# A change to a kernel

A Trainium2 kernel in raw Bass. Each change is traced through the code before it is run; then its result is given, and at the end why.

## The inputs

The reference program's inputs, by name, type and shape:

~~~text
x: float32 [32, 100, 128]
ctx_1024: float32 [32, 1444, 128]
mask_BxS2_bf1: bool [32, 1444]
g_xattn: float32 [2]
g_ffn: float32 [2]
L0_xattn_Wq1: float32 [128, 128]
L0_xattn_Wk1: float32 [128, 128]
L0_xattn_Wv1: float32 [128, 128]
L0_xattn_Wq2: float32 [128, 128]
L0_xattn_Wk2: float32 [128, 128]
L0_xattn_Wv2: float32 [128, 128]
L0_xattn_fc1_w: float32 [128, 128]
L0_xattn_fc1_b: float32 [128]
L0_xattn_fc2_w: float32 [128, 128]
L0_xattn_fc2_b: float32 [128]
L0_xattn_ln1_g: float32 [128]
L0_xattn_ln1_b: float32 [128]
L0_xattn_ln2_g: float32 [128]
L0_xattn_ln2_b: float32 [128]
L0_xattn_ln3_g: float32 [128]
L0_xattn_ln3_b: float32 [128]
L0_ffn_w_gate: float32 [512, 128]
L0_ffn_w_up: float32 [512, 128]
L0_ffn_w_down: float32 [128, 512]
L1_xattn_Wq: float32 [128, 128]
L1_xattn_bq: float32 [128]
L1_xattn_Wk: float32 [128, 128]
L1_xattn_bk: float32 [128]
L1_xattn_Wv: float32 [128, 128]
L1_xattn_bv: float32 [128]
L1_xattn_Wo: float32 [128, 128]
L1_xattn_bo: float32 [128]
L1_ffn_Wq: float32 [128, 128]
L1_ffn_bq: float32 [128]
L1_ffn_Wk: float32 [128, 128]
L1_ffn_bk: float32 [128]
L1_ffn_Wv: float32 [128, 128]
L1_ffn_bv: float32 [128]
L1_ffn_Wo: float32 [128, 128]
L1_ffn_bo: float32 [128]
L1_ffn_gW: float32 [128, 8]
L1_ffn_gb: float32 [8]
L1_ffn_W1: float32 [8, 128, 256]
L1_ffn_b1: float32 [8, 256]
L1_ffn_W2: float32 [8, 256, 128]
L1_ffn_b2: float32 [8, 128]
L1_ffn_ln1_g: float32 [128]
L1_ffn_ln1_b: float32 [128]
L1_ffn_ln2_g: float32 [128]
L1_ffn_ln2_b: float32 [128]
~~~

## The kernel

This version passes the check below. Parts that the changes do not touch are left out, as marked.

~~~python
from contextlib import ExitStack
import concourse.bass as bass
from concourse import mybir
F32 = mybir.dt.float32
F32R = mybir.dt.float32r
BF16 = mybir.dt.bfloat16
U8 = mybir.dt.uint8
U32 = mybir.dt.uint32
ALU = mybir.AluOpType
ACT = mybir.ActivationFunctionType
AX = mybir.AxisListType
D = 128
T = 100
S = 1444
BATCH = 32
GROUP = 4
GROUPS = BATCH // GROUP
TG = GROUP * T
HEADS, HD = 16, 8
HG = 4
HQ = HEADS * T
KT = -(-S // D)
REST = S - (KT - 1) * D
CHUNK = 482
SPAD = 3 * CHUNK
PADK = KT * D
CHUNKS = [(c * CHUNK, min(CHUNK, S - c * CHUNK)) for c in range(3)]
QCH = -(-HQ // D)
PAIRED = 2 * 2 * T
INNER = 512
EXPERTS, FF = 8, 256
# ... lines 32 to 46 left out
PAIRS = BATCH // PAIR
A_NORMS, A_TURNS, UNITS = 6, 5, BATCH // GROUP
# ... lines 49 to 81 left out
attx_psum b2_psum back_psum big_loaded c_chain c_cleared fe_ready fk_psum fk_ready fo_psum fpT_psum fpT_ready fq_psum
fq_ready fs_psum fu_ready fv_psum fv_ready gate_psum gate_used gexp_ready gsub_ready hb_ready kbd_ready moe_h_psum
# ... lines 84 to 92 left out
def build(nc, x, ctxn, ctxt, mask, wpack, cpack, rpack, kpack, w1, w2, b2, wgu, out):
    with ExitStack() as ctx:
        def sb(name, shape, dt=F32):
            return ctx.enter_context(nc.sbuf_tensor(name, shape, dt))
# ... lines 97 to 101 left out
        t.sem = {n: ctx.enter_context(nc.semaphore(n)) for n in SIGNALS}
# ... lines 103 to 105 left out
        t.psum = ctx.enter_context(nc.psum_tensor("psum", [D, 8, 512], F32))
        pen_dram = dram("pen_scratch", [BATCH, S])
        x1 = dram("x1_scratch", [T, BATCH, D])
        h3t = dram("h3t_scratch", [D, BATCH * T])
        att = dram("att_scratch", [D, BATCH * PAIRED])
# ... lines 111 to 123 left out
        t.ident = t.K[:, K_ID:K_ID + D]
# ... lines 125 to 131 left out
        def bank(b, rows=D, cols=512, at=0):
            return t.psum[0:rows, b, at:at + cols]
        def tok_bank(b):
            return t.psum[0:T, b, :].rearrange("p (j d) -> p j d", j=GROUP)
        def ts_(j, n=T):
            return slice(j * n, (j + 1) * n)
# ... lines 138 to 146 left out
        t.w, t.col, t.row, t.bank, t.tok_bank, t.ts_, t.linker = w, col, row, bank, tok_bank, ts_, linker
# ... lines 148 to 151 left out
def setup(nc, t, mask, wpack, cpack, rpack, kpack, b2, wgu, pen_dram):
    with ExitStack() as ctx:
        sem, wscale = t.sem, t.wscale
        WRAW = ctx.enter_context(nc.sbuf_tensor("WRAW", [D, 3 * INNER], F32))
        WTMP = ctx.enter_context(nc.sbuf_tensor("WTMP", [D, 3 * INNER], F32))
        MB = ctx.enter_context(nc.sbuf_tensor("MB0", [BATCH, S], U8))
        PEN = ctx.enter_context(nc.sbuf_tensor("PEN", [BATCH, S], F32))
        PENR = ctx.enter_context(nc.sbuf_tensor("PENR", [BATCH, S], F32R))
        any_key = ctx.enter_context(nc.sbuf_tensor("any_key", [BATCH, 1], F32))
# ... lines 161 to 174 left out
        def _(act):
# ... lines 176 to 180 left out
            for n in range(2):
                act.wait_ge(sem["m_turn_psum"], n + 1)
                nc.scalar.copy(t.M12[:, t.ts_(n, D)], t.bank(n, D, D))
# ... lines 184 to 213 left out
def stage_a(nc, t, x, ctxn, ctxt, x1, h3t):
    with ExitStack() as ctx:
        def sb(name, shape, dt=F32):
            return ctx.enter_context(nc.sbuf_tensor("a_" + name, shape, dt))
        psum, K, wscale, tanhs, ident = t.psum, t.K, t.wscale, t.tanhs, t.ident
        w, col, row, bank, tok_bank = t.w, t.col, t.row, t.bank, t.tok_bank
# ... lines 220 to 222 left out
        sem = {n: nc.alloc_semaphore(name=n) for n in A_SIGNALS}
# ... lines 224 to 231 left out
        CN = sb("CN", [D, 3, KT, D])
        P = sb("P", [D, 2 * SPAD + 2 * KT * T])
# ... lines 234 to 242 left out
        AQ = sb("AQ", [T, 2, INNER])
        AQT = sb("AQT", [D, 2, TG], BF16)
# ... lines 245 to 252 left out
        rsum = sb("rsum", [T, BATCH])
# ... lines 254 to 263 left out
        PJ = P[0:T, 0:2 * SPAD].rearrange("p (m k) -> p m k", m=2)
        PTA = P[:, 2 * SPAD:].rearrange("p (m k t) -> p m k t", m=2, k=KT)
        RT1 = P[:, 0:2 * TG].rearrange("p (m c) -> p m c", m=2)
        VS = P[0:T, 2 * TG:2 * TG + 2 * INNER].rearrange("p (m j d) -> p m j d", m=2, j=GROUP)
        E1 = P[0:T, 1824:1824 + 2 * TG].rearrange("p (m j k) -> p m j k", m=2, j=GROUP)
        E1T = P[0:T, 2624:2624 + 2 * TG].rearrange("p (m c) -> p m c", m=2)
# ... lines 270 to 281 left out
        def _(sp):
# ... lines 283 to 290 left out
            for m in range(BATCH):
# ... lines 292 to 343 left out
        def _(act):
# ... lines 345 to 359 left out
            def exponent1(u):
                p = u % 2
                act.wait_ge(sem["sm1_ready"], u + 1)
                for j in range(GROUP):
                    last = nc.scalar.activation(E1[:, p, j, :], E1[:, p, j, :], ACT.Exp, scale=DK_SCALE,
# ... lines 365 to 385 left out
            def probabilities(m):
# ... lines 387 to 389 left out
                nc.scalar.activation(PJ[:, m % 2, :].rearrange("p (c k) -> p c k", c=3),
                                     psum[0:T, 3 * (m % 2):3 * (m % 2) + 3, 0:CHUNK], ACT.Exp,
# ... lines 392 to 404 left out
            for m in range(BATCH):
                keep(m, 0)
                keep(m, 1)
                if m + 1 < BATCH:
# ... lines 409 to 411 left out
                nc.scalar.copy(RT[:, m // GROUP, t.ts_(m % GROUP)], bank(7, D, T, TG)).then_inc(sem["z2T_ready"], 1)
                if m + 1 < BATCH:
# ... lines 414 to 460 left out
        def _(pe):
            mm = nc.tensor.matmul
            def turn(b, src, signal):
                for j in range(GROUP):
                    last = nc.tensor.transpose(bank(b, D, T, j * T), src[:, j, :], ident[0:T, 0:T])
# ... lines 466 to 477 left out
            def project1(u):
# ... lines 479 to 482 left out
                for j in range(GROUP):
                    last = mm(bank(2, T, D, j * D), HT[:, u % 2, t.ts_(j)], w("v1"), start=True, stop=True)
# ... lines 485 to 488 left out
            def turn_weights(u):
# ... lines 490 to 492 left out
                for j in range(GROUP):
                    last = nc.tensor.transpose(bank(5, T, T, j * T), E1[:, u % 2, j, :], ident[0:T, 0:T])
                last.then_inc(sem["e1T_psum"], 1)
            def scores1(u):
# ... lines 497 to 499 left out
                for j in range(GROUP):
                    last = mm(bank(3 + u % 2, T, T, j * T), RT1[:, u % 2, t.ts_(j)], HT[:, u % 2, t.ts_(j)], start=True, stop=True)
                last.then_inc(sem["s1_psum"], 1)
            def weigh1(u):
# ... lines 504 to 507 left out
                for j in range(GROUP):
                    last = mm(bank(6, T, D, j * D), E1T[:, u % 2, t.ts_(j)], VS[:, u % 2, j, :], start=True, stop=True)
# ... lines 510 to 512 left out
            def scores(m):
                u, j = divmod(m, GROUP)
                if m < 2:
                    pe.wait_ge(sem["rT2_ready"], UNITS)
                else:
                    pe.wait_ge(sem["e2_ready"], m - 1)
                pe.wait_ge(ct_loaded[m % 3], (m // 3 + 1) * 16)
                for c in range(3):
                    mm(bank(3 * (m % 2) + c, T, CHUNK), RT[:, u, t.ts_(j)], CT[:, m % 3, c * CHUNK:(c + 1) * CHUNK],
                       start=True, stop=True).then_inc(sem["s2_psum"], 1)
# ... lines 523 to 528 left out
            def weigh(m, first, last):
                for k in range(first, last):
                    rows = D if k < KT - 1 else REST
                    x_ = mm(bank(7, D, T, TG), CN[0:rows, m % 3, k, :], PTA[0:rows, m % 2, k, :],
                            start=(k == 0), stop=(k == KT - 1))
                return x_
            scores(0)
            cut(0)
            for m in range(BATCH):
                if m + 1 < BATCH:
                    scores(m + 1)
                pe.wait_ge(sem["e2_ready"], m + 1)
                for r in range(3):
# ... lines 542 to 545 left out
                    for k in range(4 * r, 4 * r + 4):
                        rows = D if k < KT - 1 else REST
                        x_ = nc.tensor.transpose(bank(6 + r % 2, rows, T, (k % 4) * T), PJ[:, m % 2, k * D:k * D + rows],
                                                 ident[0:T, 0:T])
                    x_.then_inc(sem["pT_psum"], 1)
                pe.wait_ge(cn_loaded[m % 3], (m // 3 + 1) * 32)
                pe.wait_ge(sem["pT_ready"], m * 3 + 2)
                weigh(m, 0, 8)
                if m + 1 < BATCH:
                    cut(m + 1)
                pe.wait_ge(sem["pT_ready"], m * 3 + 3)
                weigh(m, 8, KT).then_inc(sem["z2T_psum"], 1)
            def values2(u):
# ... lines 559 to 561 left out
                for j in range(GROUP):
                    last = mm(bank(1, T, D, j * D), RT[:, u, t.ts_(j)], w("v2"), start=True, stop=True)
# ... lines 564 to 574 left out
            def outer(u):
                pe.wait_ge(sem["f1_ready"], u + 1)
                for j in range(GROUP):
                    last = mm(bank(1, T, D, j * D), HT2[:, u % 2, t.ts_(j)], w("fc2"), start=True, stop=True)
# ... lines 579 to 588 left out
            def gate_up(j):
                def step(u):
# ... lines 591 to 596 left out
                    mm(bank(b, T), HQT[:, u % 2, t.ts_(j)], t.wq_int[:, 0:INNER], start=True, stop=True)
                    mm(bank(b + 1, T), HQT[:, u % 2, t.ts_(j)], t.wq_int[:, INNER:2 * INNER], start=True, stop=True)\
                        .then_inc(sem["gu_psum"], 1)
                return step
            def down(j):
                def step(u):
# ... lines 603 to 606 left out
                    for c in range(4):
                        x_ = nc.tensor.transpose(bank(3, D, T, c * T), AQ[:, m % 2, c * D:(c + 1) * D], ident[0:T, 0:T])
                    x_.then_inc(sem["aqT_psum"], 1)
# ... lines 610 to 612 left out
                    for c in range(4):
                        x_ = mm(bank(2, T, D, j * D), AQT[:, m % 2, t.ts_(c)],
                                t.wq_int[:, 2 * INNER + c * D:2 * INNER + (c + 1) * D], start=(c == 0), stop=(c == 3))
                    x_.then_inc(sem["down_psum"], 1)
# ... lines 617 to 623 left out
        def _(dve):
# ... lines 625 to 672 left out
            for m in range(BATCH):
# ... lines 674 to 767 left out
    after = not last or j + 2 < GROUP
# ... lines 769 to 792 left out
def stage_b(nc, t, ctxt, mask, pen_dram, h3t, att):
    with ExitStack() as ctx:
        def sb(name, shape, dt=F32):
            return ctx.enter_context(nc.sbuf_tensor("b_" + name, shape, dt))
        sem, psum, K, W, xbq = t.sem, t.psum, t.K, t.W, t.xbq
        w, col, bank, ts_ = t.w, t.col, t.bank, t.ts_
# ... lines 799 to 908 left out
        def _(pool):
# ... lines 910 to 913 left out
            def spread_tiles(g, j):
                n = g * GROUP + j
                q = ts_(j % GROUP)
# ... lines 917 to 925 left out
            def spread_stacks(g, j):
                n = g * GROUP + j
                q = ts_(j % GROUP)
# ... lines 929 to 933 left out
            def low_keys(g, j):
# ... lines 935 to 938 left out
                pl.tensor_tensor(KL[:, :], KF[:, 0:S], KH[:, j % 2, :].bitcast(F32), ALU.subtract).then_inc(sem["kl_ready"], 1)
# ... lines 940 to 977 left out
        def _(act):
# ... lines 979 to 999 left out
            def exponent(n, kt, a):
                act.wait_ge(sem["st_psum"], n * 2 * KT + (2 * kt + a + 1))
                if a == 0:
                    wait(act, sem["pv_done"], n * KT + (kt - 1))
                nc.scalar.activation(PT[:, kt % 2, 2 * a:2 * a + 2, :], psum[:, 2 * a:2 * a + 2, 0:TG],
                                     ACT.Exp).then_inc(sem["pt_ready"], 1)
# ... lines 1006 to 1008 left out
            def slots(g, first, last):
                for j in range(GROUP):
                    n = g * GROUP + j
                    keys, highs = find(g, j, last, "key"), find(g, j, last, "value")
                    for kt in range(KT):
                        exponent(n, kt, 0)
                        exponent(n, kt, 1)
# ... lines 1016 to 1032 left out
            gather(BATCH)
        @block.tensor
        def _(pe):
            mm = nc.tensor.matmul
            pe.wait_ge(sem["b_cleared"], 2)
            def job(at, ahead, g, j, kind, i):
# ... lines 1039 to 1084 left out
                else:
                    pe.wait_ge(sem["mx_ready"], n + 1)
                    m = nc.tensor.transpose(bank(b, QCH, D), mx[:, 0:QCH], t.ident)
# ... lines 1088 to 1103 left out
            def weigh(g, j, kt):
                n = g * GROUP + j
                pe.wait_ge(sem["pt_ready"], n * 2 * KT + (2 * kt + 2))
                if kt == 0:
                    wait(pe, sem["att_free"], n)
                    pe.wait_ge(sem["v_drained"], 3 * (n + 1))
                for b in range(2):
                    for r in range(4):
                        m = mm(psum[32 * r:32 * r + 32, 6, b * 2 * T:(b + 1) * 2 * T], V[:, j % 2, kt, 4 * b + r, :],
                               PT[:, kt % 2, 2 * b + r // 2, (r % 2) * 2 * T:(r % 2 + 1) * 2 * T],
                               start=(kt == 0 and b == 0), stop=(kt == KT - 1), tile_position=(0, 32 * r),
                               skip_group_check=True)
                m.then_inc(sem["pv_done"], 1)
            def slots(g, first, last):
                for j in range(GROUP):
# ... lines 1119 to 1123 left out
                    for kt in range(KT):
# ... lines 1125 to 1130 left out
                        weigh(g, j, kt)
# ... lines 1132 to 1142 left out
        def _(dve):
# ... lines 1144 to 1149 left out
            def drain(at, ahead, g, j, kind, i):
# ... lines 1151 to 1195 left out
                else:
# ... lines 1197 to 1199 left out
                    v.tensor_tensor(NML[:, :], bank(b, QCH, D), NMH[:, :].bitcast(F32), ALU.subtract)\
# ... lines 1201 to 1209 left out
                if what[2] != "value":
                    drain(i, 0, *what)
            first_links = state["n"]
            state["n"], state["base"] = 0, first_links
            slots(0, True, False)
            assert state["n"] == B_LINKS, state["n"]
            for g in range(1, GROUPS - 1):
                state["n"] = 0
                state["base"] = g * B_LINKS + first_links
                slots(g, False, False)
            state["n"] = 0
            state["base"] = (GROUPS - 1) * B_LINKS + first_links
            slots(GROUPS - 1, False, True)
            drain(END, 0, GROUPS - 1, GROUP + 1, "result", 0)
def stage_c(nc, t, x1, att, w1, w2, out):
    with ExitStack() as ctx:
        def sb(name, shape, dt=F32):
            return ctx.enter_context(nc.sbuf_tensor("c_" + name, shape, dt))
        def places(name, count):
            return [ctx.enter_context(nc.semaphore(f"{name}{p}")) for p in range(count)]
        psum, K, tanhs, ident = t.psum, t.K, t.tanhs, t.ident
        w, col, row, bank, tok_bank = t.w, t.col, t.row, t.bank, t.tok_bank
        sem = {n: ctx.enter_context(nc.semaphore(n)) for n in C_SIGNALS}
        var, rstd_ready, shifted, normed = (places(n, C_NORMS) for n in ("c_var", "c_rstd", "c_shifted", "c_normed"))
        turned, tokT = places("c_turned", C_TURNS), places("c_tokT", C_TURNS)
        loaded, stored = places("c_loaded", 2), places("c_stored", 2)
        XIN = sb("XIN", [T, 2, GROUP, D])
        AIN = sb("AIN", [D, 2, GROUP, PAIRED])
        X = sb("X", [T, UNITS, GROUP, D])
        Y = sb("Y", [T, UNITS, GROUP, D])
        YT = sb("YT", [D, UNITS, TG])
        H = sb("H", [T, 3, GROUP, D])
        HT = sb("HT", [D, TG])
        OT = sb("OT", [D, TG])
        FQ = sb("FQ", [D, 2, TG])
# ... lines 1245 to 1251 stand in the diff
        U2 = sb("U2", [T, 2, GROUP, D])
        U3 = sb("U3", [T, 2, GROUP, D])
        OUT = sb("OUT", [T, 2, GROUP, D])
        HE = sb("HE", [D, 2, 2, TG])
        WT = sb("WT", [EXPERTS, 2, TG])
        W1 = sb("W1", [D, FT * D])
        W2 = sb("W2", [D, FT * D])
        rows = sb("rows", [T, 3, D])
        peak = sb("peak", [T, 2, 8])
        inv = sb("inv", [T, 2, HEADS])
        gt = sb("gt", [T, UNITS, 7, GROUP * EXPERTS])
        gi = sb("gi", [T, 2, GROUP * EXPERTS], U32)
        sm = sb("sm", [T, 2, 2, GROUP])
        stats_ = sb("stats", [T, C_NORMS, 2, GROUP, 6])
        mv = sb("mv", [T, C_NORMS, 2, GROUP, 2])
        ve = sb("ve", [T, C_NORMS, 2, GROUP])
        rs = sb("rs", [T, C_NORMS, 2, GROUP])
        nb = sb("nb", [T, C_NORMS, 2, GROUP])
        half = sb("half", [T, GROUP])
        LAST = UNITS - 1
        SLOTS = 2 * GROUP
        PIECES = UNITS * SLOTS
        block = ctx.enter_context(nc.Block())
        def wide(r):
            return rows[:, r, :].unsqueeze(1).to_broadcast([T, GROUP, D])
        @block.sync
        def _(sp):
            def load(u):
                sp.dma_start(AIN[:, u % 2, :, :].rearrange("p j c -> p (j c)"),
                             att[:, u * GROUP * PAIRED:(u + 1) * GROUP * PAIRED]).then_inc(loaded[u % 2], 16)
                sp.dma_start(XIN[:, u % 2, :, :], x1[:, u * GROUP:(u + 1) * GROUP, :]).then_inc(loaded[u % 2], 16)
            load(0)
            load(1)
            sp.dma_start(W1[:, :], w1).then_inc(sem["big_loaded"], 16)
# ... lines 1286 to 1296 left out
        def _(pool):
# ... lines 1298 to 1313 left out
            def spread(u):
# ... lines 1315 to 1317 left out
                for j in range(GROUP):
                    pl.tensor_tensor(KBD[:, u % 2, j, :].rearrange("p (h k) -> p h k", h=4),
                                     FK[:, u % 2, t.ts_(j)].unsqueeze(1).to_broadcast([D, 4, T]),
# ... lines 1321 to 1356 left out
                leave(u)
        @block.scalar
        def _(act):
            def normalise(k, u, src, dst):
                p = u % 2
                act.wait_ge(shifted[k], u + 1)
                for j in range(GROUP):
                    last = nc.scalar.activation(dst[:, j, :], src[:, j, :], ACT.Identity, scale=rs[:, k, p, j:j + 1],
                                                bias=nb[:, k, p, j:j + 1])
                last.then_inc(normed[k], 1)
            def enter(u):
                if u >= 3:
                    act.wait_ge(sem["r_used"], u - 2)
                normalise(0, u, X[:, u], H[:, u % 3])
            def turned0(u):
                act.wait_ge(turned[0], u + 1)
                if u:
                    act.wait_ge(sem["fv_psum"], u)
                nc.scalar.copy(HT[:, :], bank(7, D, TG)).then_inc(tokT[0], 1)
            def keys(u):
                act.wait_ge(sem["fk_psum"], u + 1)
                if u >= 2:
                    act.wait_ge(sem["kbd_ready"], (u - 1) * GROUP)
                nc.scalar.activation(FK[:, u % 2, :], bank(7, D, TG), ACT.Identity, bias=col("fk")).then_inc(sem["fk_ready"], 1)
            def queries(u):
                act.wait_ge(sem["fq_psum"], u + 1)
                if u >= 2:
                    act.wait_ge(sem["fs_psum"], (u - 1) * SLOTS)
                nc.scalar.activation(FQ[:, u % 2, :], bank(7, D, TG), ACT.Identity, bias=t.xbq[:, 1:2],
                                     scale=DK_SCALE).then_inc(sem["fq_ready"], 1)
            def values(u):
                act.wait_ge(sem["fv_psum"], u + 1)
                if u >= 2:
                    act.wait_ge(sem["fo_psum"], (u - 1) * SLOTS)
                nc.scalar.copy(VS[:, u % 2, :, :, :].rearrange("p j a d -> p (j a) d")[:, :, 0:HD],
# ... lines 1392 to 1398 stand in the diff
                    act.wait_ge(sem["fo_psum"], k - 1)
                nc.scalar.copy(PT[:, k % 2, :, :], psum[0:T, 4:6, 0:TG]).then_inc(sem["fpT_ready"], 1)
            def outputs(m):
                act.wait_ge(sem["fo_psum"], 2 * m + 2)
                if m:
                    act.wait_ge(sem["back_psum"], m)
                nc.scalar.copy(OS[:, :], bank(6, D, TG)).then_inc(sem["os_ready"], 1)
            def turned1(u):
                act.wait_ge(turned[1], u + 1)
                nc.scalar.activation(OT[:, :], bank(7, D, TG), ACT.Identity, bias=col("fv")).then_inc(tokT[1], 1)
            def middle(u):
                normalise(1, u, U2[:, u % 2], Y[:, u])
            def turned2(u):
                act.wait_ge(turned[2], u + 1)
                nc.scalar.copy(YT[:, u, :], bank(7, D, TG)).then_inc(tokT[2], 1)
            def gate_exponent(u):
                act.wait_ge(sem["gsub_ready"], u + 1)
                nc.scalar.activation(gt[:, u, 1, :], gt[:, u, 1, :], ACT.Exp).then_inc(sem["gexp_ready"], 1)
            def weights_turned(u):
                act.wait_ge(sem["wT_psum"], u + 1)
                if u >= 2:
                    act.wait_ge(sem["b2_psum"], u - 1)
                nc.scalar.copy(WT[:, u % 2, :], bank(7, EXPERTS, TG)).then_inc(sem["wT_ready"], 1)
            def rectify(n):
                u, e = divmod(n, EXPERTS)
                for f in range(2):
                    act.wait_ge(sem["moe_h_psum"], 2 * n + f + 1)
                    if f == 0 and n >= 2:
                        act.wait_ge(sem["moe_y_psum"], n - 1)
                    c = CB1 + 2 * e + f
                    nc.scalar.activation(HE[:, n % 2, f, :], bank((2 * n + f) % 4, D, TG), ACT.Relu,
                                         bias=t.C[:, c:c + 1]).then_inc(sem["moe_h_ready"], 1)
            def leave(u):
                if u >= 2:
                    act.wait_ge(stored[u % 2], 16 * (u // 2))
                normalise(2, u, U3[:, u % 2], OUT[:, u % 2])
            enter(0)
            turned0(0)
            keys(0)
# ... lines 1438 to 1443 stand in the diff
                    outputs(k // 2 - 1)
                if s == 3 and b < LAST:
                    enter(b + 1)
# ... lines 1447 to 1454 stand in the diff
                    gate_exponent(b - 2)
                if b < LAST:
                    if s == 3:
                        turned0(b + 1)
                    if s == 4:
                        keys(b + 1)
                    if s == 5:
                        queries(b + 1)
                    if s == 6:
                        values(b + 1)
                if s == 7 and b:
                    turned2(b - 1)
            outputs(BATCH - 1)
            weights_turned(0)
            for n in range(PIECES):
                u, e = divmod(n, EXPERTS)
                rectify(n)
                if n == 0:
                    turned1(LAST)
                if n == 1:
                    gate_exponent(LAST - 1)
                if n == 6:
                    middle(LAST)
                if n == EXPERTS + 1:
                    turned2(LAST)
                if n == EXPERTS + 4:
                    gate_exponent(LAST)
                if e == 2 and u:
                    leave(u - 1)
                if e == 3 and u < LAST:
                    weights_turned(u + 1)
            leave(LAST)
        @block.tensor
        def _(pe):
            mm = nc.tensor.matmul
            def turn(src, signal):
                for j in range(GROUP):
                    last = nc.tensor.transpose(bank(7, D, T, j * T), src[:, j, :], ident[0:T, 0:T])
                last.then_inc(signal, 1)
            def project(b, lhsT, rhs, signal, width=D):
                for j in range(GROUP):
                    last = mm(bank(b, T, width, j * width), lhsT[:, t.ts_(j)], rhs, start=True, stop=True)
                last.then_inc(signal, 1)
            def attended(u):
                pe.wait_ge(loaded[u % 2], 32 * (u // 2 + 1))
                if u:
                    pe.wait_ge(sem["fv_ready"], u)
                    pe.wait_ge(sem["fu_ready"], (u - 1) * GROUP)
                if u >= 3:
                    pe.wait_ge(sem["gate_used"], u - 2)
                for j in range(GROUP):
                    for c in range(4):
                        m = mm(bank(7, T, D, j * D), AIN[:, u % 2, j, t.ts_(c)], w(f"xo{c}"), start=(c == 0), stop=(c == 3))
# ... lines 1508 to 1513 stand in the diff
            def keys(u):
                pe.wait_ge(tokT[0], u + 1)
                if u:
                    pe.wait_ge(sem["fu_ready"], (u - 1) * GROUP + 2)
                mm(bank(7, D, TG), w("fk"), HT[:, :], start=True, stop=True).then_inc(sem["fk_psum"], 1)
            def queries(u):
                pe.wait_ge(sem["fk_ready"], u + 1)
                mm(bank(7, D, TG), w("fq"), HT[:, :], start=True, stop=True).then_inc(sem["fq_psum"], 1)
            def values(u):
                pe.wait_ge(sem["fq_ready"], u + 1)
                if u:
                    pe.wait_ge(sem["fu_ready"], (u - 1) * GROUP + 3)
                project(7, HT, w("fv"), sem["fv_psum"])
            def scores(k):
                m, c = divmod(k, 2)
                u, j = divmod(m, GROUP)
                pe.wait_ge(sem["kbd_ready"], m + 1)
                pe.wait_ge(sem["fq_ready"], u + 1)
                if k >= 2:
                    pe.wait_ge(sem["sub_ready"], k - 1)
                for b in range(2):
                    r = 2 * c + b
                    dims = slice(32 * r, 32 * r + 32)
                    x_ = mm(bank(2 * (k % 2) + b, T, TG), FQ[dims, u % 2, t.ts_(j)], KBD[dims, u % 2, j, :],
                            start=True, stop=True, tile_position=(32 * r, 0))
                x_.then_inc(sem["fs_psum"], 1)
            def turn_pieces(k):
                pe.wait_ge(sem["fe_ready"], k + 1)
# ... lines 1542 to 1548 stand in the diff
                u, j = divmod(m, GROUP)
                pe.wait_ge(sem["fpT_ready"], k + 1)
                pe.wait_ge(sem["fv_ready"], u + 1)
                if m and not c:
                    pe.wait_ge(sem["os_ready"], m)
                for a in range(8):
                    r, q = a % 4, 2 * c + a // 4
                    x_ = mm(psum[32 * r:32 * r + 32, 6, q * T:(q + 1) * T], VS[:, u % 2, j, 8 * c + a, :],
                            PT[:, k % 2, a // 4, t.ts_(r)], start=True, stop=True, tile_position=(0, 32 * r), skip_group_check=True)
                x_.then_inc(sem["fo_psum"], 1)
            def back(m):
                u, j = divmod(m, GROUP)
                pe.wait_ge(sem["os_ready"], m + 1)
                if j == 0:
                    if u:
                        pe.wait_ge(tokT[1], u)
                    else:
                        pe.wait_ge(sem["x_ready"], 2)
                if j == 1:
                    if u < LAST:
                        pe.wait_ge(tokT[0], u + 2)
                    else:
                        pe.wait_ge(sem["r_used"], u)
                if j == 2:
                    pe.wait_ge(sem["fq_ready"], min(u + 2, UNITS))
                if j == 3:
                    if u:
                        pe.wait_ge(tokT[2], u)
                    else:
                        pe.wait_ge(sem["fv_ready"], 2)
                for q in range(4):
                    x_ = nc.tensor.transpose(bank(7, T, D, q * D), OS[:, t.ts_(q)], ident)
                x_.then_inc(sem["back_psum"], 1)
            def turn1(u):
                pe.wait_ge(sem["fu_ready"], (u + 1) * GROUP)
                if u + 2 < UNITS:
                    pe.wait_ge(sem["x_ready"], u + 3)
                elif u < LAST:
                    pe.wait_ge(sem["gate_used"], u)
                else:
                    pe.wait_ge(sem["u_ready"], 1)
                turn(U[:, u % 2], turned[1])
            def outer(u):
                pe.wait_ge(tokT[1], u + 1)
                pe.wait_ge(sem["fu_ready"], min((u + 1) * GROUP + 1, BATCH))
                project(7, OT, w("fo"), sem["wo_psum"])
            def turn2(u):
                pe.wait_ge(sem["y_ready"], u + 1)
                if u + 2 < UNITS:
# ... lines 1598 to 1603 stand in the diff
            def gate(u):
                pe.wait_ge(tokT[2], u + 1)
                pe.wait_ge(sem["fu_ready"], min((u + 2) * GROUP, BATCH))
                project(7, YT[:, u], t.W[:, WGATE:WGATE + EXPERTS], sem["gate_psum"], EXPERTS)
            def turn_weights(u):
                pe.wait_ge(sem["w_ready"], u + 1)
                if u == 0:
                    pe.wait_ge(sem["gate_used"], LAST)
                elif u == 1:
                    pe.wait_ge(sem["r_used"], UNITS)
                elif u == 2:
                    pe.wait_ge(sem["gate_used"], UNITS)
                else:
                    pe.wait_ge(sem["u_ready"], u)
                for j in range(GROUP):
                    x_ = nc.tensor.transpose(bank(7, EXPERTS, T, j * T), gt[:, u, 6, j * EXPERTS:(j + 1) * EXPERTS], ident[0:T, 0:T])
                x_.then_inc(sem["wT_psum"], 1)
            def bias(u):
                pe.wait_ge(sem["wT_ready"], u + 1)
                project(7, WT[:, u % 2], t.B2[:, :], sem["b2_psum"])
            def hidden(n):
                u, e = divmod(n, EXPERTS)
                if e == 0:
                    pe.wait_ge(tokT[2], u + 1)
                for f in range(2):
                    c = 2 * e + f
                    if n >= 2:
                        pe.wait_ge(sem["moe_h_ready"], 2 * n + f - 3)
                    mm(bank((2 * n + f) % 4, D, TG), W1[:, c * D:(c + 1) * D], YT[:, u, :],
                       start=True, stop=True).then_inc(sem["moe_h_psum"], 1)
            def expert(n):
                e = n % EXPERTS
                pe.wait_ge(sem["moe_h_ready"], 2 * n + 2)
                if n >= 2:
                    pe.wait_ge(sem["moe_y_used"], n - 1)
                for j in range(GROUP):
                    for f in range(2):
                        c = 2 * e + f
                        x_ = mm(bank(4 + n % 2, T, D, j * D), HE[:, n % 2, f, t.ts_(j)], W2[:, c * D:(c + 1) * D],
                                start=(f == 0), stop=(f == 1))
                x_.then_inc(sem["moe_y_psum"], 1)
            attended(0)
            turn0(0)
            keys(0)
            queries(0)
# ... lines 1649 to 1661 stand in the diff
                    if s == 0:
                        attended(b + 1)
                    if s == 3:
                        turn0(b + 1)
                    if s == 4:
                        keys(b + 1)
                    if s == 5:
                        queries(b + 1)
                    if s == 6:
                        values(b + 1)
                if b:
                    if s == 1:
                        turn1(b - 1)
                    if s == 2:
# ... lines 1676 to 1682 stand in the diff
            hidden(0)
            turn_weights(0)
            hidden(1)
            bias(0)
            for n in range(PIECES):
                u, e = divmod(n, EXPERTS)
                expert(n)
                if n + 2 < PIECES:
                    hidden(n + 2)
                if n == 0:
                    turn1(LAST)
                if n == 1:
                    outer(LAST)
                if n == EXPERTS + 1:
                    turn2(LAST)
                if n == EXPERTS + 2:
                    gate(LAST)
                if e == 3 and u < LAST:
                    turn_weights(u + 1)
                if e == 5 and u < LAST:
                    bias(u + 1)
        @block.vector
        def _(dve):
            v = nc.vector
            link, state = t.linker(dve, sem["c_chain"])
            ts = v.tensor_scalar
            ts(rows[:, 0, :], t.R[:, RROW["xbo"]:RROW["xbo"] + D], tanhs[:, 1:2], None, ALU.mult)
            ts(rows[:, 1, :], t.R[:, RROW["fln2g"]:RROW["fln2g"] + D], tanhs[:, 3:4], None, ALU.mult)
            ts(rows[:, 2, :], t.R[:, RROW["fln2b"]:RROW["fln2b"] + D], tanhs[:, 3:4], None, ALU.mult).then_inc(sem["c_cleared"], 1)
            def moments(k, u, src):
                p = u % 2
                for j in range(GROUP):
                    last = v.bn_stats(stats_[:, k, p, j, :], src[:, j, :])
                link(last, plain=True)
                for j in range(GROUP):
                    last = v.bn_aggr(mv[:, k, p, j, :], stats_[:, k, p, j, :])
                link(last)
                ts(ve[:, k, p, :], mv[:, k, p, :, 1], EPS, None, ALU.add).then_inc(var[k], 1)
            def shift(k, u):
                p = u % 2
                dve.wait_ge(rstd_ready[k], u + 1)
                v.scalar_tensor_tensor(out=nb[:, k, p, :], in0=mv[:, k, p, :, 0], scalar=-1.0, in1=rs[:, k, p, :],
                                       op0=ALU.mult, op1=ALU.mult).then_inc(shifted[k], 1)
            def enter(u):
                dve.wait_ge(sem["attx_psum"], u + 1)
                dve.wait_ge(sem["xin_ready"], u + 1)
                v.scalar_tensor_tensor(out=X[:, u, :, :], in0=tok_bank(7), scalar=tanhs[:, 1:2], in1=XIN[:, u % 2, :, :],
                                       op0=ALU.mult, op1=ALU.add).then_inc(sem["x_ready"], 1)
                dve.wait_ge(sem["x_ready"], u + 1)
                moments(0, u, X[:, u])
            def subtract(k):
                p = k % 2
# ... lines 1735 to 1744 stand in the diff
                u, j = divmod(m, GROUP)
                dve.wait_ge(sem["back_psum"], m + 1)
                if u >= 2:
                    dve.wait_ge(turned[1], u - 1)
                fo = bank(7, T).rearrange("p (h d) -> p h d", h=HEADS)
                link(v.reciprocal(inv[:, m % 2, :], fo[:, :, HD]))
                v.tensor_tensor(U[:, u % 2, j, :].rearrange("p (h d) -> p h d", h=HEADS), fo[:, :, 0:HD],
                                inv[:, m % 2, :].unsqueeze(2).to_broadcast([T, HEADS, HD]), ALU.mult).then_inc(sem["fu_ready"], 1)
            def residual(u):
                dve.wait_ge(sem["wo_psum"], u + 1)
                dve.wait_ge(sem["hb_ready"], u + 1)
                if u >= 2:
                    dve.wait_ge(normed[1], u - 1)
                v.tensor_tensor(U2[:, u % 2, :, :], tok_bank(7), H[:, u % 3, :, :], ALU.add).then_inc(sem["r_used"], 1)
                dve.wait_ge(sem["r_used"], u + 1)
                moments(1, u, U2[:, u % 2])
            shape = [T, GROUP, EXPERTS]
            def ge(u, a):
                return gt[:, u, a, :].rearrange("p (j e) -> p j e", j=GROUP)
            def gate_first(u):
                dve.wait_ge(sem["gate_psum"], u + 1)
                v.tensor_tensor(ge(u, 0), bank(7, T, 32).rearrange("p (j e) -> p j e", j=GROUP),
                                t.R[:, RGB:RGB + EXPERTS].unsqueeze(1).to_broadcast(shape), ALU.add).then_inc(sem["gate_used"], 1)
                dve.wait_ge(sem["gate_used"], u + 1)
                link(v.tensor_reduce(sm[:, u % 2, 0, :], ge(u, 0), AX.X, ALU.max))
                v.tensor_tensor(ge(u, 1), ge(u, 0), sm[:, u % 2, 0, :].unsqueeze(2).to_broadcast(shape), ALU.subtract)\
                    .then_inc(sem["gsub_ready"], 1)
            def gate_top(u):
                dve.wait_ge(sem["gexp_ready"], u + 1)
                link(v.tensor_reduce(sm[:, u % 2, 1, :], ge(u, 1), AX.X, ALU.add))
                link(v.reciprocal(sm[:, u % 2, 1, :], sm[:, u % 2, 1, :]))
                link(v.tensor_tensor(ge(u, 0), ge(u, 1), sm[:, u % 2, 1, :].unsqueeze(2).to_broadcast(shape), ALU.mult), plain=True)
                for j in range(GROUP):
                    last = v.max(gt[:, u, 3, j * EXPERTS:(j + 1) * EXPERTS], gt[:, u, 0, j * EXPERTS:(j + 1) * EXPERTS])
                link(last, plain=True)
            def gate_place(u):
                for j in range(GROUP):
                    cols = slice(j * EXPERTS, (j + 1) * EXPERTS)
                    last = v.max_index(gi[:, u % 2, cols], gt[:, u, 3, cols], gt[:, u, 0, cols])
                link(last)
                link(v.tensor_copy(gt[:, u, 4, :], gi[:, u % 2, :]))
            def gate_weights(u):
                iota = K[0:T, K_IOTA:K_IOTA + EXPERTS].unsqueeze(1).to_broadcast(shape)
                for n, dst in ((0, 2), (1, 5)):
                    last = v.tensor_tensor(ge(u, dst), iota, ge(u, 4)[:, :, n:n + 1].to_broadcast(shape), ALU.is_equal)
                link(last)
                for n, dst in ((0, 2), (1, 5)):
                    last = v.tensor_tensor(ge(u, dst), ge(u, dst), ge(u, 3)[:, :, n:n + 1].to_broadcast(shape), ALU.mult)
                link(last)
                v.tensor_tensor(gt[:, u, 6, :], gt[:, u, 2, :], gt[:, u, 5, :], ALU.add).then_inc(sem["w_ready"], 1)
            def first(u):
                dve.wait_ge(sem["b2_psum"], u + 1)
                if u >= 2:
                    dve.wait_ge(normed[2], u - 1)
                v.tensor_tensor(U3[:, u % 2, :, :], tok_bank(7), Y[:, u, :, :], ALU.add).then_inc(sem["u_ready"], 1)
                dve.wait_ge(sem["u_ready"], u + 1)
            def add(n):
                u, e = divmod(n, EXPERTS)
                dve.wait_ge(sem["moe_y_psum"], n + 1)
                for j in range(GROUP):
                    last = v.scalar_tensor_tensor(out=U3[:, u % 2, j, :], in0=tok_bank(4 + n % 2)[:, j, :],
                                                  scalar=gt[:, u, 6, j * EXPERTS + e:j * EXPERTS + e + 1], in1=U3[:, u % 2, j, :],
                                                  op0=ALU.mult, op1=ALU.add)
                last.then_inc(sem["moe_y_used"], 1)
                dve.wait_ge(sem["moe_y_used"], n + 1)
# ... lines 1810 to 1815 stand in the diff
                    divide(k // 2 - 1)
                if s == 0 and b >= 2:
# ... lines 1818 to 1825 stand in the diff
                    if s == 6:
                        gate_place(b - 2)
                    if s == 7:
                        gate_weights(b - 2)
                if b < LAST:
                    if s == 1:
                        enter(b + 1)
                    if s == 2:
                        shift(0, b + 1)
                if b and s == 3:
                    residual(b - 1)
            divide(BATCH - 1)
            gate_first(LAST - 1)
            for n in range(PIECES):
                u, e = divmod(n, EXPERTS)
                if e == 0:
                    first(u)
                add(n)
                if n == 2:
                    residual(LAST)
                if n == 3:
                    gate_top(LAST - 1)
                    gate_place(LAST - 1)
                    gate_weights(LAST - 1)
                if n == 4:
                    shift(1, LAST)
                if n == EXPERTS + 3:
                    gate_first(LAST)
                if n == EXPERTS + 5:
                    gate_top(LAST)
                    gate_place(LAST)
                    gate_weights(LAST)
                if e == 1 and u:
                    shift(2, u - 1)
                if e == EXPERTS - 1:
                    moments(2, u, U3[:, u % 2])
            shift(2, LAST)
def kernel(**inputs):
# ... lines 1864 to 1939 left out
    out = nc.dram_tensor("out_tokens", [T, BATCH, D], F32, kind="ExternalOutput").ap()
# ... lines 1941 to 1943 left out
~~~

## The check

Each version is built for the chip and then run in the instruction-level simulator with its race detector on. The run must end, and the outputs must be finite and agree with the reference within bounds. A version can fail by a data race, a semaphore race, a deadlock, NaN or inf, wrong values, a read of memory that it has not written, or a refusal by the build. The simulator fills memory that was never written with NaN and refuses most reads of bytes that still belong to an earlier tile. The race detector takes semaphore waits and drains, with what follows from them, as order. Queue order serves between TensorE's matmuls and transposes, except in the row-tile case below; on another engine it does not order a compute instruction's write after an earlier compute instruction's read, whatever the distance. It also counts as data races, when nothing orders them, two engines on one PSUM bank and 32-partition quadrant, reads included; two matmuls from different row tiles of one tiling mode into one bank and quadrant; and two Pool instructions in which different Q7 cores both read or both write the same 16 partitions, the cores being counted from each operand's start partition. A wait on an engine's compute instruction covers its earlier compute instructions. Most reads of SBUF or PSUM bytes last written under another tensor's name are refused, padding included.

## Change 1, to the kernel above

~~~diff
--- before.py
+++ after.py
@@ -1245,7 +1245,7 @@
         FK = sb("FK", [D, 2, TG])
         KBD = sb("KBD", [D, 2, GROUP, TG])
         VS = sb("VS", [T, 2, GROUP, HEADS, 32])
-        P = sb("P", [T, 2, HQ // 2])
+        P = sb("P", [T, 3, HQ // 2])
         PT = sb("PT", [T, 2, 2, TG])
         OS = sb("OS", [D, TG])
         U = sb("U", [T, 2, GROUP, D])
@@ -1392,7 +1392,7 @@
                                bank(7, T).rearrange("p (a d) -> p a d", d=HD)).then_inc(sem["fv_ready"], 1)
             def exponent(k):
                 act.wait_ge(sem["sub_ready"], k + 1)
-                nc.scalar.activation(P[:, k % 2, :], P[:, k % 2, :], ACT.Exp).then_inc(sem["fe_ready"], 1)
+                nc.scalar.activation(P[:, k % 3, :], P[:, k % 3, :], ACT.Exp).then_inc(sem["fe_ready"], 1)
             def keep(k):
                 act.wait_ge(sem["fpT_psum"], k + 1)
                 if k >= 2:
@@ -1438,6 +1438,7 @@
             queries(0)
             values(0)
             exponent(0)
+            exponent(1)
             for k in range(PIECES):
                 b, s = divmod(k, SLOTS)
                 if s % 2 == 0 and k:
@@ -1447,8 +1448,8 @@
                 if s == 5 and b:
                     middle(b - 1)
                 keep(k)
-                if k + 1 < PIECES:
-                    exponent(k + 1)
+                if k + 2 < PIECES:
+                    exponent(k + 2)
                 if s == 1 and b:
                     turned1(b - 1)
                 if s == 1 and b >= 2:
@@ -1508,6 +1509,8 @@
                 m.then_inc(sem["attx_psum"], 1)
             def turn0(u):
                 pe.wait_ge(normed[0], u + 1)
+                if u:
+                    pe.wait_ge(sem["fu_ready"], (u - 1) * GROUP + 1)
                 if u >= 2:
                     pe.wait_ge(sem["r_used"], u - 1)
                 turn(H[:, u % 3], turned[0])
@@ -1542,7 +1545,7 @@
                 if k:
                     pe.wait_ge(sem["fpT_ready"], k)
                 for a in range(8):
-                    x_ = nc.tensor.transpose(bank(4 + a // 4, T, T, (a % 4) * T), P[:, k % 2, t.ts_(a)], ident[0:T, 0:T])
+                    x_ = nc.tensor.transpose(bank(4 + a // 4, T, T, (a % 4) * T), P[:, k % 3, t.ts_(a)], ident[0:T, 0:T])
                 x_.then_inc(sem["fpT_psum"], 1)
             def weigh(k):
                 m, c = divmod(k, 2)
@@ -1598,6 +1601,7 @@
                     pe.wait_ge(sem["fv_ready"], u + 3)
                 elif u < LAST:
                     pe.wait_ge(sem["r_used"], u + 1)
+                    pe.wait_ge(sem["fu_ready"], BATCH - 1)
                 else:
                     pe.wait_ge(sem["u_ready"], 2)
                 turn(Y[:, u], turned[2])
@@ -1649,13 +1653,12 @@
             values(0)
             scores(0)
             scores(1)
+            scores(2)
             for k in range(PIECES):
                 b, s = divmod(k, SLOTS)
-                if k + 2 < PIECES:
-                    scores(k + 2)
+                turn_pieces(k)
                 if s % 2 == 0 and k:
                     back(k // 2 - 1)
-                turn_pieces(k)
                 if s == 0 and b >= 2:
                     gate(b - 2)
                 if b < LAST:
@@ -1676,7 +1679,12 @@
                         outer(b - 1)
                     if s == 7:
                         turn2(b - 1)
-                weigh(k)
+                if s == 5:
+                    weigh(k)
+                if k + 3 < PIECES:
+                    scores(k + 3)
+                if s != 5:
+                    weigh(k)
             pe.wait_ge(sem["big_loaded"], 32)
             back(BATCH - 1)
             gate(LAST - 1)
@@ -1735,10 +1743,10 @@
                 dve.wait_ge(sem["fs_psum"], k + 1)
                 sc = psum[0:T, 2 * p:2 * p + 2, 0:TG].rearrange("p b (h k) -> p b h k", h=4)
                 link(v.tensor_reduce(peak[:, p, :], sc, AX.X, ALU.max))
-                if k >= 2:
-                    dve.wait_ge(sem["fpT_psum"], k - 1)
+                if k >= 3:
+                    dve.wait_ge(sem["fpT_psum"], k - 2)
                 for b in range(2):
-                    last = v.tensor_tensor(P[:, p, b * TG:(b + 1) * TG].rearrange("p (h k) -> p h k", h=4), sc[:, b, :, :],
+                    last = v.tensor_tensor(P[:, k % 3, b * TG:(b + 1) * TG].rearrange("p (h k) -> p h k", h=4), sc[:, b, :, :],
                                            peak[:, p, 4 * b:4 * b + 4].unsqueeze(2).to_broadcast([T, 4, T]), ALU.subtract)
                 last.then_inc(sem["sub_ready"], 1)
             def divide(m):
@@ -1810,6 +1818,7 @@
             enter(0)
             shift(0, 0)
             subtract(0)
+            subtract(1)
             for k in range(PIECES):
                 b, s = divmod(k, SLOTS)
                 if s % 2 == 0 and k:
@@ -1818,8 +1827,8 @@
                     gate_first(b - 2)
                 if s == 5 and b:
                     shift(1, b - 1)
-                if k + 1 < PIECES:
-                    subtract(k + 1)
+                if k + 2 < PIECES:
+                    subtract(k + 2)
                 if b >= 2:
                     if s == 4:
                         gate_top(b - 2)
~~~

### Trace

1. Hunks in order.
- `P` goes from 2 to 3 slots of HQ//2 = 800 floats, so 3200 more bytes per partition.
- ACT `exponent` works in place on `P[:, k % 3, :]`. `exponent(1)` joins the prologue, and the loop issues `exponent(k + 2)`.
- PE `turn0(u)` gains a wait `fu_ready >= (u-1)*4+1` for u >= 1.
- `turn_pieces` reads `P[:, k % 3]` into banks 4 and 5.
- `turn2` for u = 6 gains `fu_ready >= 31`.
- The PE loop adds `scores(2)` to the prologue and puts `turn_pieces(k)` first. `scores(k + 3)` comes late: after `weigh(k)` at s = 5, before it otherwise.
- DVE `subtract(k)` writes `P[:, k % 3]` after `fpT_psum >= k-2` when k >= 3. `subtract(1)` joins the prologue, and the loop issues `subtract(k + 2)`.

2. Slots of `P`. `subtract(3)` writes slot 0 after `fpT_psum >= 1`, which is `turn_pieces(0)`. `subtract(30)` writes slot 0 after count 28, which is `turn_pieces(27)`, also slot 0. `subtract(63)` writes slot 0 after count 61, which is `turn_pieces(60)`. The PE read followed `exponent(k-3)` through `fe_ready`, so ACT's in-place write is covered too. `exponent(k)` waits `sub_ready >= k+1`, and `turn_pieces(k)` waits `fe_ready >= k+1`. Slots 1 and 2 are first written by `subtract(1)` and `subtract(2)`. Every read uses the writer's index, so no NaN enters here.

3. Does `peak[:, p, :]`, still two slots, suffer a write after a read on DVE? `subtract(k)` waits `fs_psum >= k+1`. `scores(k)` itself waited `sub_ready >= k-1`, which is `subtract(k-2)` complete. For k = 2 that is `sub_ready >= 1`. The reuse is ordered through PE, not by DVE queue order.

4. Score banks. `scores(k)` writes banks 2*(k%2) and the next one.
- Prologue `scores(2)` goes to banks 0 and 1 after `sub_ready >= 1`.
- At k = 30, `scores(33)` goes to banks 2 and 3 after `sub_ready >= 32`, which is `subtract(31)`.
- At k = 60, `scores(63)` waits `sub_ready >= 62`, which is `subtract(61)`.
- Row tiles: r = 2c+b with c = k%2, so a given bank always gets the same row tile, and running one piece further ahead mixes none.

5. Banks 4, 5 and 6. `turn_pieces(k)` waits `fpT_ready >= k`, which is `keep(k-1)`, before rewriting banks 4 and 5. `weigh(k)` waits `fpT_ready >= k+1`, and for even k > 0 `os_ready >= m`. `keep(k)` waits `fo_psum >= k-1` before rewriting `PT[k%2]`. These guards do not depend on where `scores` stands.

6. Bank 7 is where old protection may have come from the moved `scores(k+2)`. Readers are traced through a unit b.
- s = 0: `back(4b-1)` waits `tokT[2] >= b-1`, the reader of the preceding `turn2(b-2)`; for b = 1 it waits `fv_ready >= 2`. `gate(b-2)` waits `fu_ready >= 4b`. `attended(b+1)` waits `fu_ready >= 4b` and, for b >= 2, `gate_used >= b-1`.
- s = 1: `turn1(b-1)` waits `x_ready >= b+2`; at b = 7 it waits `gate_used >= 6`.
- s = 2: `back(4b)` waits `tokT[1] >= b`, or `x_ready >= 2` at b = 0. `outer(b-1)` waits `fu_ready >= 4b+1`.
- s = 3: `turn0(b+1)` waits `r_used >= b` when b >= 1. At b = 0 there is no `outer`, so the last reader is `divide(0)`; the new `fu_ready >= 1` covers it.

7. Rest of the unit.
- s = 4: `back(4b+1)` waits `tokT[0] >= b+2`, or at b = 7 `r_used >= 7`. `keys(b+1)` waits `fu_ready >= 4b+2`.
- s = 5: `queries` waits `fk_ready`.
- s = 6: `back(4b+2)` waits `fq_ready >= b+2`, and `values` waits `fu_ready >= 4b+3`.
- s = 7: `turn2(b-1)` waits `fv_ready >= b+2`. At b = 7 there is no `values`; the last reader is `divide(30)`, and the new `fu_ready >= 31` covers it.

8. Suspicion: at b = 7, s = 6, `back(30)` has, beside `os_ready >= 31`, only `fq_ready >= 8`, long met, while `divide(29)` last read bank 7. The moved `turn_pieces(62)` stands before it and waits `fe_ready >= 63`. `exponent(62)` waited `sub_ready >= 63`. `subtract(62)` is issued in DVE trip 60 after `divide(29)`, and a wait on it covers its earlier instructions. The hazard closes through ACT. `back(31)` after the loop waits `tokT[2] >= 7`, the reader of `turn2(6)`.

9. Same-engine reuse of `inv[:, m % 2, :]`. `back(m)` at trip 2m+2 follows `turn_pieces(2m+2)`, hence `subtract(2m+2)` in DVE trip 2m, after `divide(m-1)`. `divide(m-2)` is therefore complete. For m = 31, outside the loop, `turn_pieces(63)` implies `subtract(63)` in trip 61, after `divide(29)`.

10. Deadlock, general trip k. PE begins with `turn_pieces(k)`: it needs `exponent(k)` from ACT trip k-2 and `keep(k-1)`. DVE `subtract(k+2)` needs `scores(k+2)` from PE trip k-1 (prologue at k = 0) and `fpT_psum >= k`, which is `turn_pieces(k-1)`. ACT `exponent(k+2)` needs only that `subtract`. `scores(k+3)` needs `subtract(k+1)` from DVE trip k-1. `back(k//2-1)` needs `outputs`, which needs `fo_psum >= k`, met by `weigh(k-1)`. Everything points backwards or to an earlier place in the trip.

11. Unit crossing. At s = 5, `scores(8b+8)` needs `fq_ready >= b+2`. ACT `queries(b+1)` comes after `keep(8b+5)` and `exponent(8b+7)`; the latter needs `scores(8b+7)` from PE trip s = 4. PE `queries(b+1)` is already issued. ACT `middle(b-1)` at s = 5 needs DVE `shift(1, b-1)`, whose `residual` ran at s = 3. `kbd_ready >= 4(b+1)+1` comes from Pool, whose order is left out. In the old order this `scores` opened trip s = 6, with the same PE work before it. At s = 7 `scores(8b+10)` now precedes `weigh(8b+7)`. Only a Pool dependence on that `weigh` could close a cycle, and the printed body of `spread` shows reads of `FK` alone.

12. Other waits inside a unit. `turn0` at s = 3 waits `r_used >= b`. `residual(b-1)` stands in DVE trip s = 3 after `subtract(8b+5)`, whose `scores` was issued in PE trip s = 2. At s = 1 `turn1` waits for `enter(b+1)`, behind `subtract(8b+3)`, whose `scores` came in trip s = 0. `turn2` at s = 7 needs ACT `values(b+1)`, behind `exponent(8b+8)`, whose `scores` came in trip s = 5. No cycle is found.

13. `FQ[u%2]` and tail. ACT `queries(u)` waits `fs_psum >= (u-1)*8`, all scores of unit u-2, so the longer lead is covered. `scores`, `subtract` and `exponent` each run 64 times. `hidden(0)` and `hidden(1)` reuse banks 0 to 3 without a wait, but `turn_pieces(63)` implied `sub_ready >= 64`. `expert` on banks 4 and 5 follows `fpT_ready >= 64` in `weigh(63)`.

14. Space: 3200 bytes of growth; the tensors of the enclosing scope are left out, so the total cannot be formed. Operands keep dtype and shape; only indices move.

15. Weighing: the riskiest place is bank 7 at the end of the last unit. It closes by `turn_pieces(k)` standing before `back`, and by `pe.wait_ge(sem["fu_ready"], BATCH - 1)`. The remaining doubt lies in unseen Pool order and total space. The forecast is a pass.

Verdict before the run: it passes the check (chance of passing: 86 in 100).

### Result

The version passed the check. It also gave the right result on a Trainium2 chip.

## Why change 1 passed

A near version failed with a data race:

~~~text
PsumBankConflict: PSUM bank conflict (core 0): PE WRITE(psum) and the earlier DVE READ(psum) both use PSUM bank 7, partitions 0-31, and nothing orders them: the earlier instruction is DVE instruction #3306 and engine PE is only synchronized with DVE instructions through #3304.
Prior Instruction I-29593 : DVE TensorTensor wait:S[c_chain]>=175 out=[dt.float32@c_U_set+768:[[1024, 100], [1, 128]]] in=[dt.float32@psum_set+3584:[[4096, 100], [32, 16], [1, 8]], dt.float32@c_inv_set:[[32, 100], [1, 16], [0, 8]]] op=AluOpType.mult  update:S[fu_ready]++1
[cut]
~~~

From that version to this one:

~~~diff
--- before.py
+++ after.py
@@ -1510,4 +1510,6 @@
             def turn0(u):
                 pe.wait_ge(normed[0], u + 1)
+                if u:
+                    pe.wait_ge(sem["fu_ready"], (u - 1) * GROUP + 1)
                 if u >= 2:
                     pe.wait_ge(sem["r_used"], u - 1)
@@ -1600,4 +1602,5 @@
                 elif u < LAST:
                     pe.wait_ge(sem["r_used"], u + 1)
+                    pe.wait_ge(sem["fu_ready"], BATCH - 1)
                 else:
                     pe.wait_ge(sem["u_ready"], 2)
~~~

The tightest place is bank 7 at the end of the last unit, between `divide(30)`'s read and the transposes of `turn2(6)`. No `values(b + 1)` runs there at `b == LAST`, and `turn2(6)` otherwise waits only for `y_ready` and `r_used >= 7`. In the kernel before the change, `turn_pieces(63)` protected it: `subtract(63)` was issued in DVE trip 62, after `divide(30)`. Two pieces ahead, `subtract(63)` falls in trip 61, before it. `pe.wait_ge(sem["fu_ready"], BATCH - 1)` restores the order, since the 31st increment is `divide(30)`'s.

The near version lacks that line. Its message names a DVE read of bank 7 writing `c_U_set+768`, which is slot 1, j = 2, so an odd unit. Counting every printed `link` call before that multiply gives 64 + 16 + 14 + 31 + 6 + 24 + 10 + 10 = 175, the printed `c_chain` value, so the reader is `divide(30)`. PE is known only through #3304, likely `subtract(63)`'s last subtract. The PE writer is not named; likely `turn2(6)`, the next bank 7 write after `back(30)`.

The deciding rule, two engines on one bank and quadrant must be ordered, comes from the message and the Trainium skill's PSUM page.

The trace in hindsight. Step 7 decided it: it named `divide(30)` as the last reader before `turn2` at b = 7 and the new wait as its cover, which the near version's race confirms.

Step 13 is false in "`hidden(0)` and `hidden(1)` reuse banks 0 to 3 without a wait": `hidden(0)` has `pe.wait_ge(tokT[2], u + 1)`, and only `hidden(1)` has none. The closing fact, `sub_ready >= 64` through `turn_pieces(63)`, stands.

Step 11 rested on Pool lines left out: `spread`'s waits and its second operand are not printed. Step 14 could not form the space total. The pass settles both doubts: no deadlock arose and the build found room. The chip run gave the right result as well.

To carry over. When a softmax stage is moved one piece further ahead, recheck each shared PSUM bank whose reader was ordered only through that stage's position on the reader's queue, especially in the last unit, where intermediate users of the bank drop out.
